# A change to a kernel

A Trainium2 kernel in raw Bass. Each change is traced through the code before it is run; then its result is given, and at the end why.

## The inputs

The reference program's inputs, by name, type and shape:

~~~text
x: float32 [32, 128, 256]
ctx_1024: float32 [32, 128, 256]
g_xattn: float32 [1]
g_ffn: float32 [1]
L0_xattn_Wi: float32 [256, 256]
L0_xattn_bi: float32 [256]
L0_xattn_Wg: float32 [256, 256]
L0_xattn_bg: float32 [256]
L0_xattn_A: float32 [256, 256]
L0_xattn_Bm: float32 [256, 256]
L0_xattn_Wo: float32 [256, 256]
L0_xattn_bo: float32 [256]
L0_xattn_decay: float32 [1, 16, 1]
L0_ffn_W1: float32 [1024, 256]
L0_ffn_b1: float32 [1024]
L0_ffn_W2: float32 [256, 1024]
L0_ffn_b2: float32 [256]
~~~

## The kernel

This version passes the check below. Parts that the changes do not touch are left out, as marked.

~~~python
import concourse.bass as bass
from concourse import mybir
from contextlib import ExitStack
def build(nc, x_in, ctx_in, wsq_in, w1_in, w2_in, cols_in, rows_in, out):
    f32 = mybir.dt.float32
    f32r = mybir.dt.float32r
    f16 = mybir.dt.float16
    bf16 = mybir.dt.bfloat16
    i32 = mybir.dt.int32
    ALU = mybir.AluOpType
    ACT = mybir.ActivationFunctionType
    AX = mybir.AxisListType
    P = 128
    NC, _, TILES, D = x_in.shape
    K = D // P
    B = ctx_in.shape[3]
    T = ctx_in.shape[4]
    N = B * T
    F = w1_in.shape[2] // P
    PAIRS = F // 2
    LN_EPS, Q_EPS = 1e-5, 1e-5
    STATE_SCALE = 2.0 ** 4
    OUT_SCALE = 2.0 ** 12
    HIDDEN_SCALE = 2.0 ** -5
    WEIGHT_TOP = 2.0 ** 8
# ... lines 26 to 28 left out
    C_BI, C_BG, C_DECAY, C_B1 = 0, K, 2 * K, 3 * K
    C_GX, C_GF = 3 * K + F, 3 * K + F + 1
    NCOLS = 3 * K + F + 2
    WI, WG, BM, WA, WO = range(5)
    ctx = ExitStack()
    with ctx:
        def sb(name, shape, dt=f32):
            return ctx.enter_context(nc.sbuf_tensor(name, shape, dt))
        def sem(name):
            return ctx.enter_context(nc.semaphore(name))
        wsq = [sb(f"wsq{n}", [P, K, D]) for n in range(5)]
        wi_hi, wi_lo = sb("wi_hi", [P, K, D], f32r), sb("wi_lo", [P, K, D], f32r)
        wg_hi, wg_lo = sb("wg_hi", [P, K, D], f32r), sb("wg_lo", [P, K, D], f32r)
        bm_hi, bm_lo = sb("bm_hi", [P, K, D], f32r), sb("bm_lo", [P, K, D], f32r)
        aw_hi, aw_lo = sb("aw_hi", [P, K, D], f32r), sb("aw_lo", [P, K, D], f32r)
        a_hi, a_lo = sb("a_hi", [P, K, D], f16), sb("a_lo", [P, K, D], f16)
        wo_hi, wo_lo = sb("wo_hi", [P, K, D], f16), sb("wo_lo", [P, K, D], f16)
        w1_raw, w2_raw = sb("w1_raw", [P, K, F * P]), sb("w2_raw", [P, F, D])
# ... lines 47 to 49 left out
        cols = sb("cols", [P, NCOLS])
# ... lines 51 to 57 left out
        mx = sb("mx", [P, 3])
        mx_t = sb("mx_t", [3, 1])
        mx_d = sb("mx_d", [3, 3])
        top = sb("top", [P, 3])
        pow2 = sb("pow2", [P, 3])
        inv = sb("inv", [P, 3])
        sc = sb("sc", [P, 8])
        S_A, S_CH, I_CH, S_WO, S_X, S_H = (sc[:, n:n + 1] for n in range(6))
# ... lines 66 to 68 left out
        gpart = sb("gpart", [P, 2])
        thr = sb("thr", [P, 2])
# ... lines 71 to 74 left out
        keep = sb("keep", [P, K, B, T + 1])
# ... lines 76 to 81 left out
        ret = sb("ret", [P, K, N])
        ret_hi, ret_lo = sb("ret_hi", [P, K, N], f32r), sb("ret_lo", [P, K, N], f32r)
        inp = sb("inp", [P, K, N])
        inp_hi, inp_lo = sb("inp_hi", [P, K, N], f32r), sb("inp_lo", [P, K, N], f32r)
        rest = sb("rest", [P, K, N])
        rest_hi, rest_lo = sb("rest_hi", [P, K, N], f32r), sb("rest_lo", [P, K, N], f32r)
        gate = sb("gate", [P, 2, K, N])
        state = sb("state", [P, 2, K, N])
        m_hi, m_lo = sb("m_hi", [P, K, B], f16), sb("m_lo", [P, K, B], f16)
        m_all = sb("m_all", [P, K, B])
        s_hi, s_lo = sb("s_hi", [P, K, N], f16), sb("s_lo", [P, K, N], f16)
# ... lines 93 to 96 left out
        xt_hi = sb("xt_hi", [P, 2, K, N], f16)
        xt_lo = sb("xt_lo", [P, 2, K, N], f16)
        hid = sb("hid", [P, 2, 2, N])
        h_hi, h_lo = sb("h_hi", [P, F, N], f16), sb("h_lo", [P, F, N], f16)
        y = sb("y", [P, 2, TILES, D])
        end_hi, end_lo = sb("end_hi", [P, F, N], f16), sb("end_lo", [P, F, N], f16)
        def bank(name):
            return ctx.enter_context(nc.psum_tensor(name, [P, 512], f32))
        pre_ps = [bank("pre_ps0"), bank("pre_ps1")]
        ret_ps, inp_ps = bank("ret_ps"), bank("inp_ps")
        hid_ps = [bank("hid_ps0"), bank("hid_ps1")]
# ... lines 108 to 114 stand in the diff
        stored = [sem("stored0"), sem("stored1")]
        const_set = sem("const_set")
# ... lines 117 to 122 stand in the diff
        xh1_t = sem("xh1_t")
        shifted1, negated1 = sem("shifted1"), sem("negated1")
        ret_set, ret_hi_set, ret_lo_set = sem("ret_set"), sem("ret_hi_set"), sem("ret_lo_set")
        inp_sum, inp_set, inp_hi_set, inp_lo_set = sem("inp_sum"), sem("inp_set"), sem("inp_hi_set"), sem("inp_lo_set")
        gate_sum, gate_set = sem("gate_sum"), sem("gate_set")
        rest_set, rest_hi_set, rest_lo_set = sem("rest_set"), sem("rest_hi_set"), sem("rest_lo_set")
        m_hi_set, m_all_set, m_lo_set = sem("m_hi_set"), sem("m_all_set"), sem("m_lo_set")
        step_sum, state_set = sem("step_sum"), sem("state_set")
        s_hi_set, s_lo_set = sem("s_hi_set"), sem("s_lo_set")
        att_sum, x1_set = sem("att_sum"), sem("x1_set")
        bo_added = [sem("bo_added0"), sem("bo_added1")]
        b2_added = [sem("b2_added0"), sem("b2_added1")]
        stats2, mean2, vare2, rstd2, xh2_set = (sem(n) for n in ("stats2", "mean2", "vare2", "rstd2", "xh2_set"))
        xh2_t, xt_hi_set, xt_lo_set = sem("xh2_t"), sem("xt_hi_set"), sem("xt_lo_set")
        hid_sum, hid_set, h_hi_set, h_lo_set = sem("hid_sum"), sem("hid_set"), sem("h_hi_set"), sem("h_lo_set")
        y_sum, y_set = sem("y_sum"), sem("y_set")
        end_s_hi, end_s_lo, end_att, end_x1 = (sem(n) for n in ("end_s_hi", "end_s_lo", "end_att", "end_x1"))
        end_stats, end_mean, end_vare, end_rstd = (sem(n) for n in ("end_stats", "end_mean", "end_vare", "end_rstd"))
        end_xh, end_t, end_xt_hi, end_xt_lo = (sem(n) for n in ("end_xh", "end_t", "end_xt_hi", "end_xt_lo"))
        end_hid_sum, end_hid, end_h_hi, end_h_lo = (sem(n) for n in ("end_hid_sum", "end_hid", "end_h_hi", "end_h_lo"))
        end_y_sum, end_y, end_stored = sem("end_y_sum"), sem("end_y"), sem("end_stored")
        end_b2 = [sem("end_b2_0"), sem("end_b2_1")]
# ... lines 145 to 166 left out
                for u in range(2):
                    body((i, HEAD + u))
            for n in range(BODIES - TAIL, NC):
                body((0, n))
        def stages(c):
# ... lines 172 to 179 stand in the diff
        PAR = (NC - 1) % 2
        END_ATT, END_T, END_Y = (ret_ps, att_ps), (inp_ps, pre_ps[1 - PAR]), (inp_ps, ret_ps)
        def rows_of(t):
            return slice(t * P, (t + 1) * P)
        def quarter(w, n):
            size = F * D // QUARTERS
            return w[:, :, :].rearrange("p k n -> p (k n)")[:, n * size:(n + 1) * size]
        def side_of(n):
            size = F * D // QUARTERS
            return side[:, n * size:(n + 1) * size]
# ... lines 190 to 200 stand in the diff
        @block.sync
        def _(sp):
            def load_norm(q):
                if exists(plus(q, -2)):
                    sp.wait_ge(xh1_set, upto(plus(q, -2)))
                    sp.wait_ge(squared, upto(plus(q, -2)))
                sp.dma_start(x_norm[:, q[1] % 2, :, :], x_in[number(q)]).then_inc(x_norm_in[q[1] % 2], 16)
                sp.dma_start(cx[:, q[1] % 2, :, :, :], ctx_in[number(q)]).then_inc(cx_in[q[1] % 2], 16)
# ... lines 209 to 215 stand in the diff
            def store(q):
                sp.wait_ge(y_set, upto(q))
                sp.dma_start(out[number(q)], y[:, q[1] % 2, :, :]).then_inc(stored[q[1] % 2], 16)
            def body(c):
                norm, project, chain, attend, ffn = stages(c)
                if norm:
                    load_norm(norm)
                if chain:
                    if exists(plus(chain, -2)):
                        sp.wait_ge(x1_set, upto(plus(chain, -2)))
                    sp.dma_start(x_res[:, c[1] % 2, :, :], x_in[number(chain)]).then_inc(x_res_in[c[1] % 2], 16)
                if exists(plus(c, -3)):
                    store(plus(c, -3))
            run(sp, body)
            store((0, NC - 3))
            store(NEXT)
            for t in range(TILES):
                sp.wait_ge(end_y, t + 1)
                sp.dma_start(out[number(LAST)][:, t, :], y[:, PAR, t, :]).then_inc(end_stored, 16)
            sp.wait_ge(stored[1 - PAR], NC // 2 * 16)
            sp.wait_ge(stored[PAR], (NC // 2 - 1) * 16)
            sp.wait_ge(end_stored, TILES * 16)
        @block.gpsimd
        def _(pool):
# ... lines 240 to 246 left out
            nc.gpsimd.memset(state[:, 1, :, N - B:N], 0.0).then_inc(const_set, 1)
# ... lines 248 to 250 left out
            def rstd1_of(q):
                pool.wait_ge(mean1, upto(q))
                nc.gpsimd.tensor_tensor(ve1[:, :], mv1[:, :, 1], eps[:, :], ALU.add).then_inc(vare1, 1)
                pool.wait_ge(vare1, upto(q))
                if exists(plus(q, -1)):
                    pool.wait_ge(xh1_set, upto(plus(q, -1)))
                nc.gpsimd.tensor_tensor(rs1[:, :], ve1[:, :], minus_half[:, :], ALU.pow).then_inc(rstd1, 1)
            def shift1_of(q):
                nc.gpsimd.tensor_tensor(off1[:, :], mv1[:, :, 0], minus_one[:, :], ALU.mult).then_inc(negated1, 1)
# ... lines 260 to 266 stand in the diff
                peeled = c[1] if isinstance(c[0], int) else None
                if norm:
                    rstd1_of(norm)
                    if peeled != 0:
                        shift1_of(norm)
                if peeled == NC - 1:
                    pool.wait_ge(x_res_in[PAR], landed(LAST))
                    pool.dma_start(x_res[:, PAR, :, :], bo_g[:, :].unsqueeze(1).to_broadcast([P, TILES, D]),
                                   accum_op=ALU.add).then_inc(bo_added[PAR], 16)
                if attend:
# ... lines 277 to 279 left out
                    nc.gpsimd.tensor_tensor(ve2[:, :], mv2[:, :, 1], eps[:, :], ALU.add).then_inc(vare2, 1)
# ... lines 281 to 284 left out
                    pool.dma_start(x1[:, attend[1] % 2, :, :], b2_g[:, :].unsqueeze(1).to_broadcast([P, TILES, D]),
                                   accum_op=ALU.add).then_inc(b2_added[attend[1] % 2], 16)
                if chain and peeled != NC - 1:
                    if isinstance(c[0], int) and c[1] == 0:
                        pool.wait_ge(dve_prep, done["gates_out"])
                    if not attend:
                        pool.wait_ge(x_res_in[chain[1] % 2], landed(chain))
                    pool.dma_start(x_res[:, chain[1] % 2, :, :], bo_g[:, :].unsqueeze(1).to_broadcast([P, TILES, D]),
                                   accum_op=ALU.add).then_inc(bo_added[chain[1] % 2], 16)
            run(pool, body)
            for t in range(TILES):
                pool.wait_ge(end_mean, t + 1)
                nc.gpsimd.tensor_tensor(ve2[:, t:t + 1], mv2[:, t, 1:2], eps[:, t:t + 1], ALU.add).then_inc(end_vare, 1)
# ... lines 298 to 301 left out
                pool.dma_start(x1[:, PAR, t, :], b2_g[:, :], accum_op=ALU.add).then_inc(end_b2[t], 16)
        @block.scalar
        def _(act):
            act.dma_start(wsq[WI][:, :, :], wsq_in[WI]).then_inc(wsq_in_s[WI], 16)
            act.dma_start(cols[:, :], cols_in).then_inc(cols_in_s, 16)
            act.dma_start(wsq[WO][:, :, :], wsq_in[WO]).then_inc(wsq_in_s[WO], 16)
# ... lines 308 to 310 left out
            nc.scalar.activation(gates[:, :], cols[:, C_GX:C_GX + 2], ACT.Tanh).then_inc(act_prep, 1)
# ... lines 312 to 320 left out
            act.wait_ge(wsq_in_s[WI], 16)
            nc.scalar.copy(wi_hi[:, :, :], wsq[WI][:, :, :]).then_inc(act_prep, 1)
            act.wait_ge(wsq_in_s[WG], 16)
            nc.scalar.copy(wg_hi[:, :, :], wsq[WG][:, :, :]).then_inc(act_prep, 1)
            def ret_high(q):
                act.wait_ge(ret_set, upto(q))
                nc.scalar.copy(ret_hi[:, :, :], ret[:, :, :]).then_inc(ret_hi_set, 1)
            def inp_out(q):
                act.wait_ge(inp_sum, upto(q))
                for m in range(K):
                    last = nc.scalar.activation(inp[:, m, :], inp_ps[:, m * N:(m + 1) * N], ACT.Identity,
                                                bias=cols[:, C_BI + m:C_BI + m + 1])
                last.then_inc(inp_set, 1)
                act.wait_ge(inp_set, upto(q))
                nc.scalar.copy(inp_hi[:, :, :], inp[:, :, :]).then_inc(inp_hi_set, 1)
            def gate_out(q):
                act.wait_ge(gate_sum, upto(q))
                for m in range(K):
                    last = nc.scalar.activation(gate[:, q[1] % 2, m, :], ret_ps[:, m * N:(m + 1) * N], ACT.Sigmoid,
                                                bias=cols[:, C_BG + m:C_BG + m + 1])
                last.then_inc(gate_set, 1)
            def rest_high(q):
                act.wait_ge(rest_set, upto(q))
                nc.scalar.copy(rest_hi[:, :, :], rest[:, :, :]).then_inc(rest_hi_set, 1)
            def norm_apply(q):
                act.wait_ge(shifted1, upto(q) - 3)
                act.wait_ge(xh1_t, upto(plus(q, -1)))
                act.wait_ge(x_norm_in[q[1] % 2], landed(q))
                for t in range(TILES):
                    last = nc.scalar.activation(xh1[:, t, :], x_norm[:, q[1] % 2, t, :], ACT.Identity,
                                                bias=shift1[:, t:t + 1], scale=rs1[:, t:t + 1])
                last.then_inc(xh1_set, 1)
# ... lines 353 to 358 left out
            def hidden(q, p):
# ... lines 360 to 364 left out
                for u in range(2):
                    last = nc.scalar.activation(hid[:, p % 2, u, :], hid_ps[p % 2][:, u * N:(u + 1) * N], ACT.Relu,
                                                bias=b1_s[:, 2 * p + u:2 * p + u + 1], scale=HIDDEN_SCALE)
# ... lines 368 to 371 left out
            def tanh_step(q, j):
                act.wait_ge(step_sum, upto(q, T, j + 1))
                nc.scalar.activation(state[:, q[1] % 2, :, step_cols(j)],
                                     pre_ps[q[1] % 2][:, :].rearrange("p (k n) -> p k n", k=K)[:, :, step_cols(j)],
                                     ACT.Tanh, scale=I_CH).then_inc(state_set, 1)
# ... lines 377 to 383 stand in the diff
            def scaled_high(high, weight, by):
                act.wait_ge(wsq_in_s[weight], 16)
                nc.scalar.mul(high[:, :, :], wsq[weight][:, :, :], by).then_inc(act_prep, 1)
            def side_sign(n):
                w, piece = n // QUARTERS, n % QUARTERS
# ... lines 389 to 407 stand in the diff
            def end_normed_high(t):
                act.wait_ge(end_t, t + 1)
                nc.scalar.mul(xt_hi[:, PAR, :, rows_of(t)], END_T[t][:, 0:K * P].rearrange("p (k n) -> p k n", k=K),
                              S_X).then_inc(end_xt_hi, 1)
            def end_hidden(t, h):
# ... lines 413 to 418 left out
                for u in range(4):
                    last = nc.scalar.activation(whole[:, u * P:(u + 1) * P], hid_ps[h][:, u * P:(u + 1) * P], ACT.Relu,
                                                bias=b1_s[:, 4 * h + u:4 * h + u + 1], scale=HIDDEN_SCALE)
                last.then_inc(end_hid, 1)
                act.wait_ge(end_hid, 2 * t + h + 1)
                nc.scalar.copy(end_hi[:, 4 * h:4 * h + 4, rows_of(t)],
# ... lines 425 to 443 stand in the diff
                square(THIRD)
                side_sign(1)
            def body(c):
                norm, project, chain, attend, ffn = stages(c)
                peeled = c[1] if isinstance(c[0], int) else None
                if attend:
                    state_high(attend)
                for j in range(T):
                    if chain:
                        tanh_step(chain, j)
# ... lines 454 to 460 left out
                    if j == 3 and project:
                        inp_out(project)
# ... lines 463 to 468 left out
                    if j == 6:
                        if project:
                            rest_high(project)
# ... lines 472 to 492 left out
        def _(dve):
            def prep(name, ins):
                ins.then_inc(dve_prep, 1)
                dve.wait_ge(dve_prep, done[name])
# ... lines 497 to 506 left out
            def norm_apply(q):
                dve.wait_ge(rstd1, upto(q))
                if exists(plus(q, -1)):
                    dve.wait_ge(xh1_t, upto(plus(q, -1)))
                for t in range(TILES):
                    last = nc.vector.tensor_scalar(xh1[:, t, :], x_norm[:, q[1] % 2, t, :], mv1[:, t, 0:1],
                                                   rs1[:, t:t + 1], ALU.subtract, ALU.mult)
                last.then_inc(xh1_set, 1)
            def scan(q):
                dve.wait_ge(squared, upto(q))
                if exists(plus(q, -1)):
                    dve.wait_ge(r_carried, upto(plus(q, -1)))
                nc.vector.tensor_tensor_scan(r[:, :, :, :].rearrange("p k b t -> p (k b t)"),
                                             keep[:, :, :, :].rearrange("p k b t -> p (k b t)"),
                                             cx2[:, :, :, :].rearrange("p k b t -> p (k b t)"),
                                             0.0, ALU.mult, ALU.add).then_inc(r_set, 1)
            def retain(q):
                dve.wait_ge(xh1_t, upto(q))
                dve.wait_ge(r_set, upto(q))
                nc.vector.tensor_tensor(ret[:, :, :].rearrange("p k (t b) -> p k t b", t=T),
                                        ret_ps[:, :].rearrange("p (k t b) -> p k t b", k=K, t=T),
                                        r[:, :, :, 1:T + 1].rearrange("p k b t -> p k t b"), ALU.mult).then_inc(ret_set, 1)
            def ret_low(q):
                dve.wait_ge(ret_hi_set, upto(q))
                nc.vector.tensor_tensor(ret_lo[:, :, :], ret[:, :, :], ret_hi[:, :, :].bitcast(f32),
                                        ALU.subtract).then_inc(ret_lo_set, 1)
            def inp_low(q):
                dve.wait_ge(inp_hi_set, upto(q))
                nc.vector.tensor_tensor(inp_lo[:, :, :], inp[:, :, :], inp_hi[:, :, :].bitcast(f32),
                                        ALU.subtract).then_inc(inp_lo_set, 1)
            def rest_all(q):
                dve.wait_ge(gate_set, upto(q))
                nc.vector.scalar_tensor_tensor(out=rest[:, :, :], in0=gate[:, q[1] % 2, :, :], scalar=1.0,
                                               in1=inp[:, :, :], op0=ALU.subtract, op1=ALU.mult,
                                               reverse0=True).then_inc(rest_set, 1)
            def rest_low(q):
                dve.wait_ge(rest_hi_set, upto(q))
                nc.vector.tensor_tensor(rest_lo[:, :, :], rest[:, :, :], rest_hi[:, :, :].bitcast(f32),
                                        ALU.subtract).then_inc(rest_lo_set, 1)
            def gated_state(q, j):
                par = q[1] % 2
                if j == 0:
                    dve.wait_ge(gate_set, upto(q))
                    before = state[:, 1 - par, :, step_cols(T - 1)]
                    if exists(plus(q, -1)):
                        dve.wait_ge(state_set, upto(plus(q, -1), T))
                    else:
                        dve.wait_ge(const_set, 4)
                else:
                    before = state[:, par, :, step_cols(j - 1)]
                    dve.wait_ge(state_set, upto(q, T, j))
                now = gate[:, par, :, step_cols(j)]
                nc.vector.scalar_tensor_tensor(out=m_hi[:, :, :], in0=before, scalar=STATE_SCALE, in1=now,
                                               op0=ALU.mult, op1=ALU.mult).then_inc(m_hi_set, 1)
                nc.vector.scalar_tensor_tensor(out=m_all[:, :, :], in0=before, scalar=STATE_SCALE, in1=now,
                                               op0=ALU.mult, op1=ALU.mult).then_inc(m_all_set, 1)
                dve.wait_ge(m_all_set, fed(q, j))
                nc.vector.tensor_tensor(m_lo[:, :, :], m_all[:, :, :], m_hi[:, :, :], ALU.subtract).then_inc(m_lo_set, 1)
            def state_low(q):
                dve.wait_ge(s_hi_set, upto(q))
                nc.vector.scalar_tensor_tensor(out=s_lo[:, :, :], in0=state[:, q[1] % 2, :, :], scalar=OUT_SCALE,
                                               in1=s_hi[:, :, :], op0=ALU.mult, op1=ALU.subtract).then_inc(s_lo_set, 1)
            def residual(q):
# ... lines 570 to 574 left out
                nc.vector.scalar_tensor_tensor(out=x1[:, par, :, :], in0=att_ps[:, :].rearrange("p (t d) -> p t d", t=TILES),
                                               scalar=gate_sc[:, 0:1], in1=x_res[:, par, :, :],
                                               op0=ALU.mult, op1=ALU.add).then_inc(x1_set, 1)
# ... lines 578 to 593 left out
            def normed_low(q):
                dve.wait_ge(xt_hi_set, upto(q))
                nc.vector.scalar_tensor_tensor(out=xt_lo[:, q[1] % 2, :, :], in0=att_ps[:, :].rearrange("p (k n) -> p k n", k=K),
                                               scalar=S_X, in1=xt_hi[:, q[1] % 2, :, :],
                                               op0=ALU.mult, op1=ALU.subtract).then_inc(xt_lo_set, 1)
            def hidden_low(q, p):
                dve.wait_ge(h_hi_set, upto(q, PAIRS, p + 1))
                nc.vector.tensor_tensor(h_lo[:, 2 * p:2 * p + 2, :], hid[:, p % 2, :, :],
                                        h_hi[:, 2 * p:2 * p + 2, :], ALU.subtract).then_inc(h_lo_set, 1)
            def finish(q):
# ... lines 604 to 607 left out
                nc.vector.scalar_tensor_tensor(out=y[:, q[1] % 2, :, :], in0=y_ps[:, :].rearrange("p (t d) -> p t d", t=TILES),
                                               scalar=gate_sc[:, 1:2], in1=x1[:, q[1] % 2, :, :],
                                               op0=ALU.mult, op1=ALU.add).then_inc(y_set, 1)
            def end_state_low(t):
                dve.wait_ge(end_s_hi, t + 1)
                nc.vector.scalar_tensor_tensor(out=s_lo[:, :, rows_of(t)], in0=state[:, PAR, :, rows_of(t)],
                                               scalar=OUT_SCALE, in1=s_hi[:, :, rows_of(t)],
                                               op0=ALU.mult, op1=ALU.subtract).then_inc(end_s_lo, 1)
            def end_residual(t):
# ... lines 617 to 619 left out
                nc.vector.scalar_tensor_tensor(out=x1[:, PAR, t, :], in0=END_ATT[t][:, 0:D], scalar=gate_sc[:, 0:1],
                                               in1=x_res[:, PAR, t, :], op0=ALU.mult, op1=ALU.add).then_inc(end_x1, 1)
# ... lines 622 to 625 left out
            def end_apply(t):
                dve.wait_ge(end_rstd, t + 1)
                dve.wait_ge(xh2_t, upto(NEXT))
                nc.vector.tensor_scalar(xh2[:, t, :], x1[:, PAR, t, :], mv2[:, t, 0:1], rs2[:, t:t + 1],
                                        ALU.subtract, ALU.mult).then_inc(end_xh, 1)
            def end_normed_low(t):
                dve.wait_ge(end_xt_hi, t + 1)
                nc.vector.scalar_tensor_tensor(out=xt_lo[:, PAR, :, rows_of(t)],
                                               in0=END_T[t][:, 0:K * P].rearrange("p (k n) -> p k n", k=K),
                                               scalar=S_X, in1=xt_hi[:, PAR, :, rows_of(t)],
                                               op0=ALU.mult, op1=ALU.subtract).then_inc(end_xt_lo, 1)
            def end_hidden_low(t, h):
                dve.wait_ge(end_h_hi, 2 * t + h + 1)
                nc.vector.tensor_tensor(end_lo[:, 4 * h:4 * h + 4, rows_of(t)],
                                        hid[:, h, :, :].rearrange("p u n -> p (u n)").rearrange("p (u n) -> p u n", u=4),
                                        end_hi[:, 4 * h:4 * h + 4, rows_of(t)], ALU.subtract).then_inc(end_h_lo, 1)
            def end_finish(t):
# ... lines 643 to 645 left out
                nc.vector.scalar_tensor_tensor(out=y[:, PAR, t, :], in0=END_Y[t][:, 0:D], scalar=gate_sc[:, 1:2],
                                               in1=x1[:, PAR, t, :], op0=ALU.mult, op1=ALU.add).then_inc(end_y, 1)
            def scaled_low(name, high, part, weight, by):
                dve.wait_ge(act_prep, adone[name])
                high = high[:, :, :] if high.dtype == f16 else high[:, :, :].bitcast(f32)
# ... lines 651 to 660 stand in the diff
                                                    cx2[:, k, :, :].rearrange("p b t -> p (b t)"),
                                                    0.0, ALU.mult, ALU.add)
            prep("zero", nc.vector.memset(keep[:, :, :, :], 0.0))
            norm_stats((0, 0))
            norm_mean((0, 0))
            dve.wait_ge(cols_in_s, 16)
            for k in range(K):
                last = nc.vector.tensor_scalar(keep[:, k, :, 1:T + 1], keep[:, k, :, 1:T + 1],
                                               cols[:, C_DECAY + k:C_DECAY + k + 1], None, ALU.add)
            prep("keep", last)
            dve.wait_ge(squared, 1)
            scan_half(0)
# ... lines 673 to 710 stand in the diff
                                        ALU.mult, ALU.mult)
                nc.vector.tensor_scalar(gate_sc[:, 1:2], pow2[:, 2:3], 1.0 / HIDDEN_TOP, gates[:, 1:2], ALU.mult, ALU.mult)
                nc.vector.tensor_scalar(b1_s[:, :], cols[:, C_B1:C_B1 + F], S_H, None, ALU.mult)
                dve.wait_ge(rows_in_s, 16)
                nc.vector.tensor_scalar(b2_g[:, :], rows[:, 1, :], gates[:, 1:2], None, ALU.mult)
                prep("gates_out", nc.vector.tensor_scalar(bo_g[:, :], rows[:, 0, :], gates[:, 0:1], None, ALU.mult))
            def sums_of_partition():
                dve.wait_ge(act_prep, adone["sums"])
                prep("gpart", nc.vector.tensor_reduce(gpart[:, :], gsum[:, :].rearrange("p (w h) -> p w h", w=2),
                                                                  AX.X, ALU.add))
            def threshold():
                dve.wait_ge(pe_prep, 3)
                prep("gmean", nc.vector.tensor_scalar(thr[:, :], y_ps[:, 0:2], 1.0 / (F * P * D), Q_EPS,
                                                      ALU.mult, ALU.add))
                prep("thr", nc.vector.tensor_scalar(thr[:, :], thr[:, :], 0.5, None, ALU.mult))
            def ternary(n):
                w, piece = n // QUARTERS, n % QUARTERS
                raw = quarter((w1_raw, w2_raw)[w], piece)
                dve.wait_ge(act_prep, adone[f"side{n}"])
                nc.vector.scalar_tensor_tensor(out=quarter((w1_q, w2_q)[w], piece), in0=raw, scalar=thr[:, w:w + 1],
# ... lines 731 to 754 stand in the diff
            def body(c):
                norm, project, chain, attend, ffn = stages(c)
                peeled = c[1] if isinstance(c[0], int) else None
                for j in range(T):
                    if chain:
                        gated_state(chain, j)
                    if j == 0:
# ... lines 762 to 767 left out
                        if peeled == 1:
                            scan(project)
# ... lines 770 to 774 left out
                    if j == 2:
                        if project:
                            ret_low(project)
# ... lines 778 to 839 left out
        def _(pe):
# ... lines 841 to 892 left out
            def step(q, j):
                pe.wait_ge(m_hi_set, fed(q, j))
                for m in range(K):
                    for k in range(K):
                        for w in (a_hi, a_lo):
                            nc.tensor.matmul(pre_ps[q[1] % 2][:, m * N + j * B:m * N + (j + 1) * B],
                                             w[:, k, m * P:(m + 1) * P], m_hi[:, k, :],
                                             start=False, stop=False, skip_group_check=True)
                pe.wait_ge(m_lo_set, fed(q, j))
                for m in range(K):
                    for k in range(K):
                        last = nc.tensor.matmul(pre_ps[q[1] % 2][:, m * N + j * B:m * N + (j + 1) * B],
                                                a_hi[:, k, m * P:(m + 1) * P], m_lo[:, k, :],
                                                start=False, stop=k == K - 1, skip_group_check=True)
                last.then_inc(step_sum, 1)
# ... lines 908 to 964 left out
            def end_hidden_product(t, h):
# ... lines 966 to 970 left out
                for u in range(4):
                    terms = [(v, k) for k in range(K) for v in (xt_hi, xt_lo)]
                    for n, (v, k) in enumerate(terms):
# ... lines 974 to 977 left out
            def end_y_product(t, h):
# ... lines 979 to 981 left out
                for f in range(4 * h, 4 * h + 4):
                    for part in (end_hi, end_lo):
                        last = nc.tensor.matmul(END_Y[t][:, 0:D], part[:, f, rows_of(t)], w2_q[:, f, :],
                                                start=f == 0 and part is end_hi, stop=f == F - 1 and part is end_lo)
                if h == 1:
                    last.then_inc(end_y_sum, 1)
# ... lines 988 to 1007 stand in the diff
            from_inp((0, 0), 0)
            from_inp((0, 0), 1)
            keep_warm(WARM["rest"])
            pe.wait_ge(dve_prep, done["aw_lo"])
            from_rest((0, 0)).then_inc(step_sum, 1)
            def first():
                keep_warm(WARM_STEP)
                pe.wait_ge(dve_prep, done["a_lo"])
                step(CHUNK, 1)
# ... lines 1017 to 1026 stand in the diff
                keep_warm(WARM_STEP)
                step(CHUNK, 5)
                keep_warm(WARM_STEP)
                gate_product(NEXT_CHUNK)
                step(CHUNK, 6)
                from_inp(NEXT_CHUNK, 0)
                keep_warm(2)
                step(CHUNK, 7)
                from_inp(NEXT_CHUNK, 1)
                keep_warm(WARM["first_rest"])
                from_rest(NEXT_CHUNK)
            def body(c):
                norm, project, chain, attend, ffn = stages(c)
                peeled = c[1] if isinstance(c[0], int) else None
                for j in range(T):
                    if chain:
                        step(chain, j)
                    if ffn and j < PAIRS:
                        if peeled == 2 and j in (0, 2):
                            pe.wait_ge(dve_prep, done[f"ternary{(2, 3)[j // 2]}"])
# ... lines 1047 to 1049 left out
                    if j < TILES and attend:
                        if peeled == 1 and j == 0:
                            pe.wait_ge(dve_prep, done["wo_lo"])
# ... lines 1053 to 1055 left out
                    if j == 4 and ffn:
                        if peeled == 2:
                            pe.wait_ge(dve_prep, done[f"ternary{QUARTERS + 1}"])
# ... lines 1059 to 1062 left out
                    if ffn:
                        for f in {3: (0, 1), 5: (4, 5), 6: (6, 7)}.get(j, ()):
                            if peeled == 2 and f % 2 == 0:
                                pe.wait_ge(dve_prep, done[f"ternary{QUARTERS + f // 2}"])
# ... lines 1067 to 1077 left out
                    if peeled == 0 and j == 2:
                        pe.wait_ge(dve_prep, done["gpart"])
# ... lines 1080 to 1105 left out
def kernel(x, ctx_1024, g_xattn, g_ffn, L0_xattn_Wi, L0_xattn_bi, L0_xattn_Wg, L0_xattn_bg, L0_xattn_A,
# ... lines 1107 to 1110 left out
    P, T = 128, 8
    x, ctx = np.asarray(x), np.asarray(ctx_1024)
    B, S, D = x.shape
    NC, K, TILES = S // T, D // P, T * B // P
# ... lines 1115 to 1139 left out
~~~

## The check

Each version is built for the chip and then run in the instruction-level simulator with its race detector on. The run must end, and the outputs must be finite and agree with the reference within bounds. A version can fail by a data race, a semaphore race, a deadlock, NaN or inf, wrong values, a read of memory that it has not written, or a refusal by the build. The simulator fills memory that was never written with NaN and refuses most reads of bytes that still belong to an earlier tile.

## Change 1, to the kernel above

~~~diff
--- before.py
+++ after.py
@@ -108,7 +108,7 @@
         y_ps, att_ps = bank("y_ps"), bank("att_ps")
         cols_in_s, rows_in_s = sem("cols_in_s"), sem("rows_in_s")
         wsq_in_s = [sem(f"wsq_in{n}") for n in range(5)]
-        w1_in_s, w2_in_s = sem("w1_in_s"), sem("w2_in_s")
+        w1_in_s, w2_in_s = [sem("w1_in0"), sem("w1_in1")], sem("w2_in_s")
         x_norm_in = [sem("x_norm_in0"), sem("x_norm_in1")]
         x_res_in = [sem("x_res_in0"), sem("x_res_in1")]
         cx_in = [sem("cx_in0"), sem("cx_in1")]
@@ -117,6 +117,7 @@
         idle_set = sem("idle_set")
         dve_prep = sem("dve_prep")
         act_prep = sem("act_prep")
+        pool_prep = sem("pool_prep")
         pe_prep = sem("pe_prep")
         stats1, mean1, vare1, rstd1, xh1_set = (sem(n) for n in ("stats1", "mean1", "vare1", "rstd1", "xh1_set"))
         squared, r_carried, r_set = sem("squared"), sem("r_carried"), sem("r_set")
@@ -172,8 +173,8 @@
             if not isinstance(c[0], int):
                 return plus(c, 2), plus(c, 1), c, plus(c, -1), plus(c, -2)
             return tuple(plus(c, d) if exists(plus(c, d)) else None for d in (2, 1, 0, -1, -2))
-        SIGN_AT = {(0, 3): 0, (0, 5): 2, (0, 7): 1, (1, 0): 3, (1, 2): 4, (1, 4): 5, (1, 6): 6, (1, 7): 7}
-        TERNARY_AT = {(0, 4): 0, (0, 6): 2, (1, 1): 1, (1, 3): 3, (1, 5): 4, (2, 0): 5, (2, 1): 6, (2, 3): 7}
+        SIGN_AT = {(0, 5): 0, (0, 6): 2, (0, 7): 1, (1, 0): 3, (1, 2): 4, (1, 4): 5, (1, 6): 6, (1, 7): 7}
+        TERNARY_AT = {(0, 6): 0, (1, 0): 2, (1, 1): 1, (1, 3): 3, (1, 5): 4, (2, 0): 5, (2, 1): 6, (2, 3): 7}
         CHUNK, NEXT_CHUNK, THIRD = (0, 0), (0, 1), (0, 2)
         HIDDEN_SLOTS = (0, 1, 2, 4)
         LAST, NEXT = (0, NC - 1), (0, NC - 2)
@@ -190,11 +191,13 @@
         def step_cols(j):
             return slice(j * B, (j + 1) * B)
         QUARTERS = 4
-        PREP = ["zero", "keep", "wi_lo", "mx", "wg_lo", "mx_t", "mx_d", "bound", "top", "inv", "s_a", "sc", "bm_lo", "aw_lo",
-                "a_lo", "gpart", "gmean", "thr", "wo_lo", "ternary0", "ternary2", "gates_out"]
+        PREP = ["zero", "keep", "mx", "mx_t", "mx_d", "bound", "top", "inv", "s_ch", "s_a", "sc", "bm_lo", "aw_lo",
+                "a_lo", "gpart", "wo_lo", "gmean", "thr", "gates_out", "ternary0"]
         PREP += [f"ternary{n}" for slot, n in TERNARY_AT.items() if slot > (0, 6)]
         done = {name: n + 1 for n, name in enumerate(PREP)}
         APREP = ["gates", "wi", "wg", "bm", "aw", "a", "sums", "wo"]
+        PPREP = ["wi_lo", "wg_lo"]
+        pdone = {name: n + 1 for n, name in enumerate(PPREP)}
         APREP += [f"side{n}" for n in SIGN_AT.values()]
         adone = {name: n + 1 for n, name in enumerate(APREP)}
         block = ctx.enter_context(nc.Block())
@@ -209,7 +212,8 @@
             load_norm((0, 0))
             for n in (WG, WA, BM):
                 sp.dma_start(wsq[n][:, :, :], wsq_in[n]).then_inc(wsq_in_s[n], 16)
-            sp.dma_start(w1_raw[:, :, :], w1_in).then_inc(w1_in_s, 16)
+            for k in range(K):
+                sp.dma_start(w1_raw[:, k, :], w1_in[:, k, :]).then_inc(w1_in_s[k], 16)
             load_norm((0, 1))
             sp.dma_start(w2_raw[:, :, :], w2_in).then_inc(w2_in_s, 16)
             sp.dma_start(rows[:, :, :], rows_in).then_inc(rows_in_s, 16)
@@ -260,7 +264,14 @@
                 pool.wait_ge(negated1, upto(q) - 3)
                 pool.wait_ge(rstd1, upto(q))
                 nc.gpsimd.tensor_tensor(shift1[:, :], off1[:, :], rs1[:, :], ALU.mult).then_inc(shifted1, 1)
+            def whole_low(name, high, part, weight):
+                pool.wait_ge(act_prep, adone[name])
+                nc.gpsimd.tensor_tensor(part[:, :, :], wsq[weight][:, :, :], high[:, :, :].bitcast(f32),
+                                        ALU.subtract).then_inc(pool_prep, 1)
             rstd1_of((0, 0))
+            pool.wait_ge(xh1_set, 1)
+            whole_low("wi", wi_hi, wi_lo, WI)
+            whole_low("wg", wg_hi, wg_lo, WG)
             rstd1_of((0, 1))
             def body(c):
                 norm, project, chain, attend, ffn = stages(c)
@@ -377,7 +388,7 @@
             def half_sum(n):
                 w = (w1_raw[:, :, :].rearrange("p k n -> p (k n)") if n < 2 else
                      w2_raw[:, :, :].rearrange("p f n -> p (f n)"))
-                act.wait_ge(w1_in_s if n < 2 else w2_in_s, 16)
+                act.wait_ge(w1_in_s[n] if n < 2 else w2_in_s, 16)
                 size = F * D // 2
                 return nc.scalar.activation(w_abs[:, n, :], w[:, n % 2 * size:(n % 2 + 1) * size], ACT.Abs,
                                             accum_out=gsum[:, n:n + 1])
@@ -389,19 +400,28 @@
                 act.wait_ge(dve_prep, done["thr"])
                 nc.scalar.activation(side_of(n), quarter((w1_raw, w2_raw)[w], piece), ACT.Sign,
                                      bias=thr[:, w:w + 1]).then_inc(act_prep, 1)
+            def inp_high_first():
+                act.wait_ge(inp_sum, 1)
+                for m in range(K):
+                    last = nc.scalar.activation(inp_hi[:, m, :], inp_ps[:, m * N:(m + 1) * N], ACT.Identity,
+                                                bias=cols[:, C_BI + m:C_BI + m + 1])
+                last.then_inc(inp_hi_set, 1)
+                for m in range(K):
+                    last = nc.scalar.activation(inp[:, m, :], inp_ps[:, m * N:(m + 1) * N], ACT.Identity,
+                                                bias=cols[:, C_BI + m:C_BI + m + 1])
+                last.then_inc(inp_set, 1)
             ret_high((0, 0))
             half_sum(0)
-            inp_out((0, 0))
-            half_sum(1)
-            act.wait_ge(dve_prep, done["sc"])
+            inp_high_first()
+            act.wait_ge(dve_prep, done["s_ch"])
             scaled_high(bm_hi, BM, S_CH)
+            scaled_high(aw_hi, WA, S_CH)
             gate_out((0, 0))
-            scaled_high(aw_hi, WA, S_CH)
-            rest_high((0, 0))
+            act.wait_ge(dve_prep, done["s_a"])
             scaled_high(a_hi, WA, S_A)
             carry((0, 0))
             square((0, 1))
-            half_sum(2)
+            half_sum(1)
             def end_state_high(t):
                 act.wait_ge(state_set, upto(LAST, T, (t + 1) * (T // TILES)))
                 nc.scalar.mul(s_hi[:, :, rows_of(t)], state[:, PAR, :, rows_of(t)], OUT_SCALE).then_inc(end_s_hi, 1)
@@ -425,19 +445,21 @@
                                whole.rearrange("p (u n) -> p u n", u=4)).then_inc(end_h_hi, 1)
             def first():
                 tanh_step(CHUNK, 0)
+                half_sum(2)
+                tanh_step(CHUNK, 1)
                 half_sum(3).then_inc(act_prep, 1)
-                tanh_step(CHUNK, 1)
-                scaled_high(wo_hi, WO, S_WO)
                 tanh_step(CHUNK, 2)
                 ret_high(NEXT_CHUNK)
                 tanh_step(CHUNK, 3)
-                side_sign(0)
+                act.wait_ge(dve_prep, done["sc"])
+                scaled_high(wo_hi, WO, S_WO)
                 tanh_step(CHUNK, 4)
                 inp_out(NEXT_CHUNK)
                 tanh_step(CHUNK, 5)
-                side_sign(2)
+                side_sign(0)
                 tanh_step(CHUNK, 6)
                 gate_out(NEXT_CHUNK)
+                side_sign(2)
                 tanh_step(CHUNK, 7)
                 rest_high(NEXT_CHUNK)
                 carry(NEXT_CHUNK)
@@ -651,10 +673,18 @@
                 prep(f"{name}_lo", nc.vector.scalar_tensor_tensor(out=part[:, :, :], in0=wsq[weight][:, :, :],
                                                                   scalar=by, in1=high, op0=ALU.mult,
                                                                   op1=ALU.subtract))
-            def whole_low(name, high, part, weight):
-                dve.wait_ge(act_prep, adone[name])
-                prep(f"{name}_lo", nc.vector.tensor_tensor(part[:, :, :], wsq[weight][:, :, :],
-                                                           high[:, :, :].bitcast(f32), ALU.subtract))
+            def inp_low_first():
+                dve.wait_ge(inp_hi_set, 1)
+                for m in range(K):
+                    last = nc.vector.scalar_tensor_tensor(out=inp_lo[:, m, :], in0=inp_ps[:, m * N:(m + 1) * N],
+                                                          scalar=cols[:, C_BI + m:C_BI + m + 1],
+                                                          in1=inp_hi[:, m, :].bitcast(f32), op0=ALU.add, op1=ALU.subtract)
+                last.then_inc(inp_lo_set, 1)
+            def rest_high_first():
+                dve.wait_ge(gate_set, 1)
+                nc.vector.scalar_tensor_tensor(out=rest_hi[:, :, :], in0=gate[:, 0, :, :], scalar=1.0,
+                                               in1=inp[:, :, :], op0=ALU.subtract, op1=ALU.mult,
+                                               reverse0=True).then_inc(rest_hi_set, 1)
             def scan_half(k):
                 return nc.vector.tensor_tensor_scan(r[:, k, :, :].rearrange("p b t -> p (b t)"),
                                                     keep[:, k, :, :].rearrange("p b t -> p (b t)"),
@@ -673,38 +703,37 @@
             norm_apply((0, 0))
             scan_half(1).then_inc(r_set, 1)
             retain((0, 0))
-            whole_low("wi", wi_hi, wi_lo, WI)
-            ret_low((0, 0))
             nc.vector.tensor_reduce(mx[:, 2:3], cols[:, C_B1:C_B1 + F], AX.X, ALU.max, apply_absolute_value=True)
             dve.wait_ge(wsq_in_s[WA], 16)
             nc.vector.tensor_reduce(mx[:, 0:1], wsq[WA][:, :, :], AX.XY, ALU.max, apply_absolute_value=True)
+            ret_low((0, 0))
             dve.wait_ge(wsq_in_s[WO], 16)
             prep("mx", nc.vector.tensor_reduce(mx[:, 1:2], wsq[WO][:, :, :], AX.XY, ALU.max, apply_absolute_value=True))
-            whole_low("wg", wg_hi, wg_lo, WG)
             dve.wait_ge(pe_prep, 1)
             prep("mx_t", nc.vector.tensor_reduce(mx_t[:, :], att_ps[0:3, 0:P], AX.X, ALU.max))
             prep("mx_d", nc.vector.tensor_scalar(mx_d[:, :], ident[0:3, 0:3], mx_t[:, :], None, ALU.mult))
             dve.wait_ge(pe_prep, 2)
             nc.vector.tensor_scalar(top[:, 0:2], y_ps[:, 0:2], 2.0 ** -60, None, ALU.max)
             prep("bound", nc.vector.tensor_scalar(top[:, 2:3], y_ps[:, 2:3], HIDDEN_BOUND, None, ALU.add))
-            inp_low((0, 0))
             prep("top", nc.vector.tensor_scalar(pow2[:, :].bitcast(i32), top[:, :].bitcast(i32), 0x7F800000, None,
                                                 ALU.bitwise_and))
             prep("inv", nc.vector.reciprocal(inv[:, :], pow2[:, :]))
+            prep("s_ch", nc.vector.tensor_scalar(S_CH, inv[:, 0:1], WEIGHT_TOP * STATE_SCALE, None, ALU.mult))
+            inp_low_first()
             prep("s_a", nc.vector.tensor_scalar(S_A, inv[:, 0:1], WEIGHT_TOP, None, ALU.mult))
-            nc.vector.tensor_scalar(S_CH, inv[:, 0:1], WEIGHT_TOP * STATE_SCALE, None, ALU.mult)
             nc.vector.tensor_scalar(I_CH, pow2[:, 0:1], 1.0 / (WEIGHT_TOP * STATE_SCALE), None, ALU.mult)
             nc.vector.tensor_scalar(S_WO, inv[:, 1:2], WEIGHT_TOP, None, ALU.mult)
             nc.vector.tensor_scalar(S_X, inv[:, 2:3], HIDDEN_TOP / HIDDEN_SCALE, None, ALU.mult)
             prep("sc", nc.vector.tensor_scalar(S_H, inv[:, 2:3], HIDDEN_TOP, None, ALU.mult))
+            scaled_low("bm", bm_hi, bm_lo, BM, S_CH)
+            scaled_low("aw", aw_hi, aw_lo, WA, S_CH)
+            rest_high_first()
+            rest_all((0, 0))
+            dve.wait_ge(rest_set, 1)
+            rest_low((0, 0))
+            scaled_low("a", a_hi, a_lo, WA, S_A)
             norm_stats((0, 1))
             norm_mean((0, 1))
-            scaled_low("bm", bm_hi, bm_lo, BM, S_CH)
-            rest_all((0, 0))
-            scaled_low("aw", aw_hi, aw_lo, WA, S_CH)
-            rest_low((0, 0))
-            scan((0, 1))
-            scaled_low("a", a_hi, a_lo, WA, S_A)
             def gates_of_columns():
                 dve.wait_ge(act_prep, adone["gates"])
                 nc.vector.tensor_scalar(gate_sc[:, 0:1], pow2[:, 1:2], 1.0 / (WEIGHT_TOP * OUT_SCALE), gates[:, 0:1],
@@ -731,24 +760,24 @@
                                                in1=side_of(n), op0=ALU.is_gt, op1=ALU.min).then_inc(dve_prep, 1)
             def first():
                 gated_state(CHUNK, 1)
+                scan(NEXT_CHUNK)
                 norm_apply(NEXT_CHUNK)
-                sums_of_partition()
                 gated_state(CHUNK, 2)
                 retain(NEXT_CHUNK)
+                sums_of_partition()
                 gated_state(CHUNK, 3)
                 ret_low(NEXT_CHUNK)
-                threshold()
-                scaled_low("wo", wo_hi, wo_lo, WO, S_WO)
-                gated_state(CHUNK, 4)
                 norm_stats(THIRD)
                 norm_mean(THIRD)
-                ternary(0)
+                gated_state(CHUNK, 4)
+                scaled_low("wo", wo_hi, wo_lo, WO, S_WO)
+                threshold()
                 gated_state(CHUNK, 5)
                 inp_low(NEXT_CHUNK)
+                norm_apply(THIRD)
                 gated_state(CHUNK, 6)
-                norm_apply(THIRD)
-                ternary(2)
                 gates_of_columns()
+                ternary(0)
                 gated_state(CHUNK, 7)
                 rest_all(NEXT_CHUNK)
                 rest_low(NEXT_CHUNK)
@@ -988,20 +1017,21 @@
             def keep_warm(n):
                 for _ in range(n):
                     nc.tensor.matmul(hid_ps[1][:, 0:D], idle[:, 0:P], idle[:, :], start=True, stop=True)
-            WARM = {"start": 26, "ret": 20, "top": 8, "bm": 8, "rest": 6, "first_rest": 10}
+            WARM = {"start": 26, "ret": 20, "top": 2, "bm": 4, "rest": 2, "first_rest": 10}
             WARM_STEP = 6
             pe.wait_ge(idle_set, 1)
             keep_warm(WARM["start"])
             pe.wait_ge(const_set, 5)
             normed_t((0, 0))
             keep_warm(WARM["ret"])
-            pe.wait_ge(dve_prep, done["wi_lo"])
+            pe.wait_ge(pool_prep, pdone["wi_lo"])
             inp_product((0, 0))
             pe.wait_ge(dve_prep, done["mx"])
             nc.tensor.transpose(att_ps[0:3, 0:P], mx[:, :], ident[:, :]).then_inc(pe_prep, 1)
             pe.wait_ge(dve_prep, done["mx_d"])
             nc.tensor.matmul(y_ps[:, 0:3], ones[0:3, :], mx_d[:, :], start=True, stop=True).then_inc(pe_prep, 1)
             keep_warm(WARM["top"])
+            pe.wait_ge(pool_prep, pdone["wg_lo"])
             gate_product((0, 0))
             keep_warm(WARM["bm"])
             pe.wait_ge(dve_prep, done["bm_lo"])
@@ -1017,10 +1047,10 @@
                 normed_t(NEXT_CHUNK)
                 keep_warm(WARM_STEP)
                 step(CHUNK, 2)
+                keep_warm(WARM_STEP)
+                step(CHUNK, 3)
                 pe.wait_ge(dve_prep, done["gpart"])
                 nc.tensor.matmul(y_ps[:, 0:2], ones[:, :], gpart[:, :], start=True, stop=True).then_inc(pe_prep, 1)
-                keep_warm(WARM_STEP)
-                step(CHUNK, 3)
                 keep_warm(WARM_STEP)
                 inp_product(NEXT_CHUNK)
                 step(CHUNK, 4)
~~~

### Trace

1. Hunks in order.
 - `w1_in_s` becomes two semaphores; `pool_prep` is added.
 - `SIGN_AT` and `TERNARY_AT` move the first slots. `PREP` is reordered, and `wi_lo` and `wg_lo` move to the new `PPREP`.
 - SP loads `w1_raw` in K pieces.
 - Pool computes `wi_lo` and `wg_lo` after `xh1_set`.
 - ACT: `half_sum` waits per half. `inp_high_first` reads bank `inp_ps` twice, into `inp_hi` and `inp`. `rest_high((0, 0))` is dropped, and the scale order and `first()` are reordered.
 - DVE: `inp_low_first` reads `inp_ps`, `rest_high_first` writes `rest_hi`, and the prep order and `first()` are reordered.
 - PE: warm counts change, two waits move to `pool_prep`, and the `gpart` matmul follows step 3.

2. Counters on `dve_prep`. The list gives zero 1, keep 2, mx 3, mx_t 4, mx_d 5, bound 6, top 7, inv 8, s_ch 9, s_a 10, sc 11, bm_lo 12, aw_lo 13, a_lo 14, gpart 15, wo_lo 16, gmean 17, thr 18, gates_out 19, ternary0 20. The DVE program issues the same sequence, with `sums_of_partition` after `retain`, then `scaled_low("wo")`, `threshold()`, `gates_of_columns()`, `ternary(0)`. Ternary 2, 1, 3 follow as 21, 22, 23 by slot. The body line that issues them is left out. The counts agree.

3. Counters on `act_prep`: gates 1, wi 2, wg 3, bm 4, aw 5, a 6, sums 7, wo 8, side0 9, side2 10, side1 11. ACT issues bm, aw, a, then `half_sum(3).then_inc`, then wo, side 0, side 2, side 1. These agree.

4. Is each w1 half covered by its own semaphore? `ret_ps` holds K*N = 512 columns, and the column halves and TILES = 2 give K = 2, N = 256. A half is F*D/2 = F*P elements, which is exactly `w1_raw[:, k, :]`. `half_sum(0)` waits on `w1_in_s[0]` and `half_sum(1)` on `w1_in_s[1]`. Both precede `side_sign` on ACT, and `ternary` waits for the side. Closed.

5. Pool residuals. `pool.wait_ge(xh1_set, 1)` needs DVE `norm_apply((0, 0))`, whose `rstd1` Pool has already issued. `whole_low` waits `act_prep` 2 and 3, and ACT has waited for the raw weights before those. The operands are all SBUF, so the Pool rule against PSUM is respected. PE waits `pool_prep` 1 before `inp_product` and 2 before `gate_product`. No cycle: ACT writes both high parts before `ret_high`.

6. Deadlock before `first()`. DVE `ret_low` precedes the mx prep, so PE can finish `inp_product` and transpose. `pe_prep` 1 and 2 release mx_t and bound. DVE reaches s_ch = 9 before it waits on `inp_hi_set`. ACT does `inp_high_first` before waiting on s_ch. ACT then supplies bm and aw. `gate_out` needs PE `gate_product`, which needs `wg_lo`. DVE waits on `gate_set` only after aw_lo, and s_a = 10 precedes that. Nothing waits in a ring.

7. Deadlock in `first()`. tanh 1, then sums (7), gpart (15) after `gated_state(CHUNK, 2)`; PE waits for gpart after step 3. `threshold` needs `pe_prep` 3, which PE issues before step 4's neighbours and without needing anything DVE does later. `side_sign(0)` follows tanh 5, and tanh 5 needs `gated_state(CHUNK, 5)`, which DVE issues after `threshold`. `ternary(0)` follows `gated_state(CHUNK, 6)` and needs side0, which ACT issues before tanh 6. Side 2 has its consumer in slot (1, 0). `scan(NEXT_CHUNK)` has `square((0, 1))` and `carry((0, 0))` issued before tanh 0. Closed.

8. Who guards `inp` for `rest_high_first`? The DVE waits only `gate_set` 1. ACT increments it on the last gate activation, after both `inp` activations in its strict FIFO. The same form already covers the first of each pair of activations with only the last one signalling. `rest_all` rereads those operands, then `dve.wait_ge(rest_set, 1)` guards `rest_low`, and `rest_low` also waits `rest_hi_set` 1. The second increment of `rest_hi_set` comes from ACT only after `rest_set` 2, so no wait for 1 can be met by it. Closed.

9. Operands of `inp_low_first`: one tensor from PSUM, one from SBUF, and a pointer scalar in `cols`. The Trainium skill's PSUM page allows one PSUM tensor input, and pointer scalars do not count. The arithmetic (psum + bias) - high gives the right remainder. Legal and correct in value.

10. What orders ACT and DVE on bank `inp_ps`? ACT runs:
 `last.then_inc(inp_hi_set, 1)` after the first pair of reads, then directly the second pair `nc.scalar.activation(inp[:, m, :], inp_ps[:, m * N:(m + 1) * N], ...)`, which signals `inp_set`.
 DVE runs `dve.wait_ge(inp_hi_set, 1)` and then reads `inp_ps[:, m * N:(m + 1) * N]`. The increment it waits for is released before ACT's second pair is done. The only prior waits of DVE are prep values, `pe_prep` 2 and loads, none of which follows `inp_set`. If the DVE has reached its wait early, its m = 0 read starts as ACT's second m = 0 read starts. Both cover all 128 partitions and 256 columns of one 2 KiB bank.

11. Do two reads matter? The PSUM page states that ScalarE and VectorE must not touch the same bank and quadrant at once, reads against reads included; it raises `PSUM_COLLISION` and mostly returns wrong data. The two m halves do not help, since both lie in the same bank. The removed order had this protection: `inp_low` read only SBUF `inp` and `inp_hi`, so one engine alone drained the bank. The new DVE access has no edge to ACT's second pair in either direction. The question stays open as a fault.

12. Next use of the bank: `inp_product(NEXT_CHUNK)` writes `inp_ps` after step 3. `from_inp((0, 0), ...)` must consume `inp_lo`, and the chain through `gate_set` and the rest product covers ACT's reads. Its wait lines are left out, but nothing printed breaks this.

13. Remaining moves. `norm_stats(THIRD)` follows `norm_apply(NEXT_CHUNK)` on DVE. `norm_apply(THIRD)` waits `rstd1` 3 and `xh1_t` 2, and PE transposes the next chunk before step 2. `S_WO` and `S_X` sit before sc = 11, for which ACT waits before wo. `I_CH` precedes aw_lo, which PE awaits before `step_sum` 1. These close.

14. Weighing: counts, cycles and values all close. The one fault found is step 10: an unordered ACT and DVE pair on bank `inp_ps`. It is a likely overlap, because the DVE is released exactly when ACT begins its second pair. Residual doubt is whether the detector counts two reads of a bank as a conflict. The forecast is a PSUM bank conflict, reported as a data race.

Verdict before the run: it fails with a data race (chance of passing: 42 in 100).

### Result

The version failed with a data race.

~~~text
PsumBankConflict: PSUM bank conflict (core 0): DVE READ(inp_ps) and the earlier Activation READ(inp_ps) both use PSUM bank 3, partitions 0-31, and nothing orders them: the earlier instruction is Activation instruction #14 and engine DVE is only synchronized with Activation instructions through #12.
Prior Instruction I-371 : ACT Activation out=[dt.float32@inp_set+256:[[512, 128], [1, 256]]] in=[dt.float32@inp_ps_set+256:[[512, 128], [1, 256]], dt.float32@cols_set+1:[[16, 128], [1, 1]], 1, 0] func=ActivationFunctionType.Identity  update:S[inp_set]++1
Current Instruction I-1054 : DVE TensorScalarPtr wait:S[inp_hi_set]>=1 out=[dt.float32r@inp_lo_set:[[512, 128], [1, 256]]] in=[dt.float32@inp_ps_set:[[512, 128], [1, 256]], dt.float32@cols_set:[[16, 128], [1, 1]], dt.float32@inp_hi_set:[[512, 128], [1, 256]]] op0=AluOpType.add reverse0=False op1=AluOpType.subtract reverse1=False apply_transpose=False is_tensor_scalar_addr=False is_scalar_tensor_tensor=True is_tensor_tensor_scan=False negate_second_output=False 
~~~

## Trying a fix

Step 10 found this fault: I-1054, released by `inp_hi_set` >= 1, covers Activation only through #12, while I-371 (#14, `update:S[inp_set]++1`) still reads bank 3. The repair tried here orders `inp_low_first` after ACT's second pair; `inp_set` already signals that.

~~~diff
--- before.py
+++ after.py
@@ -676,4 +676,5 @@
             def inp_low_first():
                 dve.wait_ge(inp_hi_set, 1)
+                dve.wait_ge(inp_set, 1)
                 for m in range(K):
                     last = nc.vector.scalar_tensor_tensor(out=inp_lo[:, m, :], in0=inp_ps[:, m * N:(m + 1) * N],
~~~

`inp_set` rises on the last ACT read of `inp_ps`, so the DVE read follows both pairs. ACT waits for nothing from DVE between the two signals, so no ring forms, and no count moves. The second `inp_set` increment follows the first on ACT. The bank conflict could still have hidden a fault in the reordered prologue, likely in a left-out wait around `inp_product(NEXT_CHUNK)` or the side buffers, but the printed chains close. Chance of passing: 80 in 100.

The patched version passed the check.

The run confirms that the added wait on `inp_set` removes the bank conflict and that no second fault shows in the simulator; the patched version was not run on a chip. It cures the fault with one edge. It gives up only the chance for DVE's read of `inp_ps` to overlap ACT's second pair, which the bank forbids anyway; the rest of change 1 stays. The forecast's worry about left-out waits was a guess that the pass bears out in no line.

## Why change 1 failed

The deciding rule is on the Trainium skill's PSUM page: two engines may not use one bank and quadrant at once, reads against reads included. Before the change ACT alone read `inp_ps` in this round, and `inp_low` took its operands from SBUF. A chip would be harmed whenever the reads overlap: the page reports mostly wrong data beside the error. This kernel on a chip is not run.

The trace in hindsight. The forecast was right. Step 10 decided it, and its conclusion holds, but its list of DVE's only prior waits is incomplete: DVE also waits before that on `squared`, `rstd1`, `xh1_t`, `r_set` and `ret_hi_set`. None of these follows `inp_set`. Step 11 supplied the rule for reads against reads. Step 1 is wrong that two waits move to `pool_prep` on PE: the one for `wi_lo` moves, and the one for `wg_lo` is new, since `gate_product` was covered before by the wait for the later count `mx_d`. The result settles the doubt left in step 14, since the detector does count two reads of one bank. Step 12 rested partly on wait lines left out, and step 13's counts for `norm_apply(THIRD)` on the unprinted `upto`; the patched version passed with both unchanged, which agrees with them but tests neither alone. No second fault appeared.

To carry over. When a change makes a second engine read or write a PSUM bank, check that something orders it against each access of the other engine to the same bank and quadrant, earlier or later, reads and other columns included, and not only against the instruction that produced its operand.
